# Cross-attention, layer norms and a ternary-weight GELU feed-forward over four batches

A Trainium2 kernel in raw Bass, and a series of changes to it. Each change is traced through the code, then its result is given.

For each of four batches the tensor engine projects the context to queries and keys, forms scores, transposes the normalised input and the probabilities, and accumulates the attention output in the PSUM tensors `ps_e`. The scalar engine does the exponentials, the GELU and the high fp16 halves. The vector engine does the maxima, the low halves, the residuals and the transposes of the feed-forward weights, and the gpsimd engine does most of the normalising of the layer norms and the rounding of the feed-forward weights, which the vector engine then clamps to ternary values. After the four attention steps, `hidden` and `output` run the feed-forward, and `results` adds each output tile to `x_sb`, from which the sync engine stores it. Every dependency between engines is a semaphore count: `ctxT_ready` guards the one context buffer `ctx_sb`, `bank_read` guards the `ps_t` banks, and `y_ready` and `y_done` hand the `ps_e` banks back and forth.

## The inputs

The reference program's inputs, by name, type and shape:

~~~text
x: float32 [4, 512, 512]
ctx_1024: float32 [4, 512, 256]
L0_xattn_Wq: float32 [128, 256]
L0_xattn_bq: float32 [128]
L0_xattn_Wk: float32 [128, 256]
L0_xattn_bk: float32 [128]
L0_ffn_w1: float32 [2048, 512]
L0_ffn_b1: float32 [2048]
L0_ffn_w2: float32 [512, 2048]
L0_ffn_b2: float32 [512]
~~~

## The kernel

This version passes the check below.

~~~python
from contextlib import ExitStack
import concourse.bass as bass
from concourse import mybir
from concourse.alu_op_type import AluOpType as ALU
ACT = mybir.ActivationFunctionType
AX = mybir.AxisListType
F32 = mybir.dt.float32
F16 = mybir.dt.float16
BF16 = mybir.dt.bfloat16
U8 = mybir.dt.uint8
I32 = mybir.dt.int32
U32 = mybir.dt.uint32
LN_SCALE = 2.0 ** 10
PROB_SCALE = 2.0 ** 15
HIDDEN_TOP = 2.0 ** 14
LN_EPS = 1e-5
QUANT_EPS = 1e-8
WARM_UP = 10
ROUND = 1.5 * 2.0 ** 23
def xattn_ffn(nc, x, ctx_in, Wq, bq, Wk, bk, w1, b1, w2, b2, out):
    B, L, D = x.shape
    C = ctx_in.shape[2]
    H = Wq.shape[0]
    F = w1.shape[0]
    P = 128
    NT = L // P
    NC = C // P
    ND = D // P
    NF = F // P
    Q = 4
    R = P // Q
    NCH = 8
    WN = F * D // P
    CH = WN // NCH
    assert ctx_in.shape[1] == L and D == L and H == P and D == ND * P
    with ExitStack() as stack:
        def sb(name, shape, dt=F32):
            return stack.enter_context(nc.sbuf_tensor(name, shape, dt))
        def sem(name):
            return stack.enter_context(nc.semaphore(name))
        x_sb = sb("x_sb", [P, B, NT, D])
        w1_raw = sb("w1_raw", [P, F // R, P])
        w2_raw = sb("w2_raw", [P, D // R, F // Q])
        w1T = sb("w1T", [P, NF, ND // 2, P, 2], F16)
        x2T = sb("x2T", [P, 2, B, ND, L], F16)
        scratch = sb("scratch", [P, 2, NT, D])
        probs = scratch[:, 0]
        xn = scratch[:, 1]
        x2n = sb("x2n", [P, NT, ND // 2, P, 2])
        W_raw = x2n[:, 0:2].rearrange("p a b c s -> p a (b c s)")[:, :, 0:C]
        W_columns = W_raw.rearrange("p s (i k) -> p s k i", k=NC)
        ctx_sb = sb("ctx_sb", [P, L // R, C // Q])
        ctxT = sb("ctxT", [P, NC, L])
        qkT = sb("qkT", [P, 2, L])
        WT = sb("WT", [P, 2, NC, H])
        xnT = sb("xnT", [P, 2, ND, L], F16)
        probsT = sb("probsT", [P, 2, NT, L], F16)
        tern = sb("tern", [P, 2, CH], F16)
        abs_out = sb("abs_out", [P, CH], U8)
        x_out = sb("x_out", [P, D], U8)
        b2_sb = sb("b2_sb", [P, D])
        ident = sb("ident", [P, P])
        b1_rows = sb("b1_rows", [NF, P])
        b1_col = sb("b1_col", [P, NF])
        bqk = sb("bqk", [P, 2])
        h_scale = sb("h_scale", [P, NF])
        h_unscale = sb("h_unscale", [P, NF])
        bound = sb("bound", [P, NF])
        abs_sum = sb("abs_sum", [P, 2, NCH])
        abs_row = sb("abs_row", [P, 2])
        abs_all = sb("abs_all", [P, 2])
        scale = sb("scale", [P, 2])
        inv_scale = sb("inv_scale", [P, 2])
        stats = sb("stats", [P, NT, 6])
        mv = sb("mv", [P, NT, 2])
        var_eps = sb("var_eps", [P, NT])
        neg_mean = sb("neg_mean", [P, NT])
        xsum = sb("xsum", [P, NT])
        xsquare = sb("xsquare", [P, NT])
        rstd = sb("rstd", [P, NT])
        stats2 = sb("stats2", [P, NT, 6])
        mv2 = sb("mv2", [P, NT, 2])
        var_eps2 = sb("var_eps2", [P, NT])
        neg_mean2 = sb("neg_mean2", [P, NT])
        rstd2 = sb("rstd2", [P, NT])
        minus_half = sb("minus_half", [P, NT])
        row_max = sb("row_max", [P, NT])
        row_sum = sb("row_sum", [P, NT])
        row_inv = sb("row_inv", [P, NT])
        w1_flat = w1_raw[:].rearrange("p a b -> p (a b)")
        w2T = w1_flat[:, 0:WN // 2].bitcast(BF16).rearrange("p (k e) -> p k e", k=NF)
        gT_hi = w1_flat[:, WN // 2:WN].bitcast(F16).rearrange("p (k t) -> p k t", k=NF)
        gT_lo = scratch[:].rearrange("p a b c -> p (a b c)").bitcast(F16).rearrange("p (k t) -> p k t", k=NF)
        ps_t = [stack.enter_context(nc.psum_tensor(f"ps_t{i}", [P, L], F32)) for i in range(4)]
        ps_e = [stack.enter_context(nc.psum_tensor(f"ps_e{i}", [P, L], F32)) for i in range(4)]
        W_here, b1_here, bqk_here = sem("W_here"), sem("b1_here"), sem("bqk_here")
        ctx_here = sem("ctx_here")
        x_here = sem("x_here")
        w_here = [[sem(f"w{m + 1}_here{h}") for h in range(2)] for m in range(2)]
        b2_here, out_done = sem("b2_here"), sem("out_done")
        ident_zero, ident_done = sem("ident_zero"), sem("ident_done")
        neg_mean_done = sem("neg_mean_done")
        ln_step, rstd_done, xn_done = sem("ln_step"), sem("rstd_done"), sem("xn_done")
        ln2_step, rstd2_done, x2n_done = sem("ln2_step"), sem("rstd2_done"), sem("x2n_done")
        scaled, rounded = sem("scaled"), sem("rounded")
        probs_done = sem("probs_done")
        b2_added = sem("b2_added")
        abs_all_done = sem("abs_all_done")
        WT_ready, b1T_ready = sem("WT_ready"), sem("b1T_ready")
        ctxT_ready, qk_ready, scores_ready = sem("ctxT_ready"), sem("qk_ready"), sem("scores_ready")
        xnT_ready, probsT_ready, attn_ready = sem("xnT_ready"), sem("probsT_ready"), sem("attn_ready")
        x2T_ready, hidden_ready, y_ready = sem("x2T_ready"), sem("hidden_ready"), sem("y_ready")
        WT_done, qkT_done = sem("WT_done"), sem("qkT_done")
        exp_done, abs_done = sem("exp_done"), sem("abs_done")
        xsum_done, xsquare_done = sem("xsum_done"), sem("xsquare_done")
        probsT_hi_done, xnT_hi_done, x2T_hi_done = sem("probsT_hi_done"), sem("xnT_hi_done"), sem("x2T_hi_done")
        gelu_done, gT_hi_done = sem("gelu_done"), sem("gT_hi_done")
        stats_done, mv_done = sem("stats_done"), sem("mv_done")
        stats2_done, mv2_done = sem("stats2_done"), sem("mv2_done")
        max_done, inv_done, x2_done, y_done = sem("max_done"), sem("inv_done"), sem("x2_done"), sem("y_done")
        abs_row_done, scale_done, inv_scale_done = sem("abs_row_done"), sem("scale_done"), sem("inv_scale_done")
        tern_done, turned_done = sem("tern_done"), sem("turned_done")
        bound_step, h_scale_done, w2T_done = sem("bound_step"), sem("h_scale_done"), sem("w2T_done")
        b1_col_done = sem("b1_col_done")
        minus_half_done, zeros_done = sem("minus_half_done"), sem("zeros_done")
        bank_read = [sem(f"bank_read{j}") for j in range(4)]
        LAST = B - 1
        def n_xn(b):
            return 3 * b - 1 if b else 0
        def n_probs(b):
            return n_xn(b) + 1
        def n_x2(b):
            return n_probs(b + 1) + 1 if b < LAST else AFTER_A + GROUPS
        AFTER_A = n_probs(LAST) + 2
        GROUPS = NF // 4
        def n_hidden(b, g):
            first = isinstance(b, int) and b == 0
            return AFTER_A + g if first else AFTER_A + GROUPS * b + 1 + g
        BY_DVE = 2
        BY_ACT = 3
        W1_PLAN = [[[], [], [], [], []], [[], [], [], [], []], [[], [0, 1], [2], [], []], [[], [3, 4], [5], [6], [7]]]
        def chunk_views(m, c):
            if m == 0:
                src = w1_raw[:].rearrange("p (q k) e -> p q k e", q=Q)[:, :, 2 * c:2 * c + 2]
                dst = w1T[:, 2 * c:2 * c + 2].rearrange("p k h f s -> p (k h f s)").bitcast(U32).rearrange(
                    "p (k h q r) -> p q (k h) r", k=2, h=ND // 2, q=Q)
            else:
                src = w2_raw[:].rearrange("p e (k c) -> p e k c", c=R)[:, :, 2 * c:2 * c + 2]
                dst = w2T[:, 2 * c:2 * c + 2].rearrange("p k (e r) -> p e k r", r=R)
            return src, dst
        def whole_view(m, c):
            src, _ = chunk_views(m, c)
            return src.bitcast(F16 if m == 0 else BF16)[:, :, :, 0:src.shape[-1]]
        def chunk_shape(m, flat):
            if m == 0:
                return flat.rearrange("p (q k e) -> p q k e", q=Q, k=2)
            return flat.rearrange("p (e k c) -> p e k c", k=2, c=R)
        X2_AFTER = [1] * LAST + [NT - 2]
        x_tiles = x.rearrange("b (t p) d -> b p t d", p=P)
        ctx_view = ctx_in.rearrange("b (tb r) (q c) -> b q r tb c", r=R, q=Q)
        out_tiles = out.rearrange("b (t p) d -> b p t d", p=P)
        w_views = [w1.rearrange("(fb r) (q d) -> q r fb d", r=R, q=Q), w2.rearrange("(eb r) (q f) -> q r eb f", r=R, q=Q)]
        b1_view = b1.rearrange("(q k c) -> k q c", q=Q, k=NF)
        raws = [w1_raw, w2_raw]
        block = stack.enter_context(nc.Block())
        @block.sync
        def _(sp):
            def load_ctx(b):
                if b:
                    sp.wait_ge(ctxT_ready, b)
                for q in range(Q):
                    sp.dma_start(ctx_sb[q * R:(q + 1) * R], ctx_view[b, q]).then_inc(ctx_here, 16)
            def load_x(b):
                if b:
                    sp.wait_ge(x_here, 16 * b)
                sp.dma_start(x_sb[:, b], x_tiles[b]).then_inc(x_here, 16)
            def load_w(m, h):
                n = raws[m].shape[1] // 2
                for q in range(Q):
                    sp.dma_start(raws[m][q * R:(q + 1) * R, h * n:(h + 1) * n, :],
                                 w_views[m][q, :, h * n:(h + 1) * n, :]).then_inc(w_here[m][h], 16)
            load_ctx(0)
            load_x(0)
            sp.dma_start(bqk[:, 0:1], bq.rearrange("(p a) -> p a", a=1)).then_inc(bqk_here, 16)
            sp.dma_start(bqk[:, 1:2], bk.rearrange("(p a) -> p a", a=1)).then_inc(bqk_here, 16)
            load_ctx(1)
            load_x(1)
            load_w(0, 0)
            load_ctx(2)
            load_w(0, 1)
            load_x(2)
            load_ctx(3)
            load_x(3)
            load_w(1, 0)
            sp.dma_start(b2_sb[:], b2.rearrange("(a d) -> a d", a=1).to_broadcast([P, D])).then_inc(b2_here, 16)
            load_w(1, 1)
            with sp.Fori(0, B) as b:
                for t in range(NT):
                    sp.wait_ge(y_done, NT * b + t + 1)
                    sp.dma_start(out_tiles[b, :, t], x_sb[:, b, t]).then_inc(out_done, 16)
            sp.wait_ge(out_done, 16 * B * NT)
        @block.gpsimd
        def _(pool):
            def inverse_std(b, mv_t, ready, ve, nm, step_done, r, r_done):
                pool.wait_ge(ready, NT * b + NT)
                nc.gpsimd.tensor_scalar(ve[:], mv_t[:, :, 1], LN_EPS, None, ALU.add).then_inc(step_done, 1)
                nc.gpsimd.tensor_scalar(nm[:], mv_t[:, :, 0], -1.0, None, ALU.mult).then_inc(step_done, 1)
                pool.wait_ge(step_done, 2 * b + 2)
                nc.gpsimd.tensor_tensor(r[:], ve[:], minus_half[:], ALU.pow).then_inc(r_done, 1)
                pool.wait_ge(r_done, b + 1)
            def mean_of_sums(b):
                pool.wait_ge(xsum_done, NT * (b - BY_ACT + 1))
                nc.gpsimd.tensor_scalar(neg_mean[:], xsum[:], -1.0 / D, 1.0, ALU.mult, ALU.mult).then_inc(neg_mean_done, 1)
            def inverse_std_of_sums(b):
                n = b - BY_ACT
                pool.wait_ge(xsquare_done, NT * (n + 1))
                nc.gpsimd.tensor_scalar(var_eps[:], xsquare[:], 1.0 / D, LN_EPS, ALU.mult, ALU.add).then_inc(ln_step, 1)
                pool.wait_ge(ln_step, 2 * BY_ACT + n + 1)
                nc.gpsimd.tensor_tensor(rstd[:], var_eps[:], minus_half[:], ALU.pow).then_inc(rstd_done, 1)
                pool.wait_ge(rstd_done, b + 1)
            def layernorm(b):
                if b < BY_ACT:
                    inverse_std(b, mv, mv_done, var_eps, neg_mean, ln_step, rstd, rstd_done)
                else:
                    inverse_std_of_sums(b)
                if b:
                    pool.wait_ge(xnT_ready, ND * b)
                for t in range(NT if b else BY_DVE):
                    nc.gpsimd.tensor_scalar(xn[:, t], x_sb[:, b, t], neg_mean[:, t:t + 1], rstd[:, t:t + 1],
                                            ALU.add, ALU.mult).then_inc(xn_done, 1)
            def layernorm2(b):
                inverse_std(b, mv2, mv2_done, var_eps2, neg_mean2, ln2_step, rstd2, rstd2_done)
                if b:
                    pool.wait_ge(x2T_ready, ND * b)
                else:
                    pool.wait_ge(WT_ready, 1)
                for t in range(NT):
                    nc.gpsimd.tensor_scalar(x2n[:, t].rearrange("p h (q c) s -> p q h (c s)", q=Q),
                                            x_sb[:, b, t].rearrange("p (q h c) -> p q h c", q=Q, h=ND // 2),
                                            neg_mean2[:, t:t + 1], rstd2[:, t:t + 1],
                                            ALU.add, ALU.mult).then_inc(x2n_done, 1)
            def normalise_probs(b):
                for t in range(NT):
                    pool.wait_ge(inv_done, NT * b + t + 1)
                    nc.gpsimd.tensor_scalar(probs[:, t], probs[:, t], row_inv[:, t:t + 1], PROB_SCALE,
                                            ALU.mult, ALU.mult).then_inc(probs_done, 1)
            def add_b2(b):
                if b == 0:
                    pool.wait_ge(b2_here, 16)
                for t in range(NT):
                    pool.wait_ge(x2n_done, NT * b + t + 1)
                    nc.gpsimd.tensor_tensor(x_sb[:, b, t], x_sb[:, b, t], b2_sb[:], ALU.add).then_inc(b2_added, 1)
            def weight_total(m):
                pool.wait_ge(abs_row_done, m + 1)
                nc.gpsimd.partition_all_reduce(abs_all[:, m:m + 1], abs_row[:, m:m + 1], P,
                                               bass.bass_isa.ReduceOp.add).then_inc(abs_all_done, 1)
            def round_weights(m, chunks):
                pool.wait_ge(inv_scale_done, m + 1)
                for c in chunks:
                    src, _ = chunk_views(m, c)
                    nc.gpsimd.tensor_scalar(src, src, inv_scale[:, m:m + 1], ROUND, ALU.mult,
                                            ALU.add).then_inc(scaled, 1)
                    pool.wait_ge(scaled, NCH * m + c + 1)
                    nc.gpsimd.tensor_scalar(whole_view(m, c), src, -ROUND, 1.0, ALU.add,
                                            ALU.mult).then_inc(rounded, 1)
            def unscale(c):
                pool.wait_ge(turned_done, NCH + c + 1)
                for k in (2 * c, 2 * c + 1):
                    nc.gpsimd.tensor_scalar(w2T[:, k], w2T[:, k], h_unscale[:, k:k + 1], 1.0,
                                            ALU.mult, ALU.mult).then_inc(w2T_done, 1)
            nc.gpsimd.memset(ident[:], 0.0).then_inc(ident_zero, 1)
            pool.wait_ge(ident_zero, 1)
            nc.gpsimd.affine_select(out=ident[:], in_=ident[:], compare_op=ALU.not_equal, fill=1.0, base=0,
                                    pattern=[[-1, P]], channel_multiplier=1).then_inc(ident_done, 1)
            pool.wait_ge(minus_half_done, 1)
            layernorm(0)
            normalise_probs(0)
            for b in range(B):
                if BY_ACT <= b + 1 < B:
                    mean_of_sums(b + 1)
                if b < LAST:
                    normalise_probs(b + 1)
                if b == 1:
                    weight_total(0)
                if b < LAST:
                    layernorm(b + 1)
                if b == 1:
                    round_weights(0, (0, 1, 2, 3))
                elif b == 2:
                    round_weights(0, (4, 5, 6, 7))
                elif b == LAST:
                    weight_total(1)
                    round_weights(1, range(NCH))
                layernorm2(b)
            for c in range(NCH):
                unscale(c)
            for b in range(B):
                add_b2(b)
        @block.tensor
        def _(pe):
            def project(b, e_free):
                pe.wait_ge(ctxT_ready, b + 1)
                for s in range(2):
                    e_free(s)
                    for k in range(NC):
                        mm = nc.tensor.matmul(ps_e[s][:], WT[:, s, k], ctxT[:, k], start=(k == 0), stop=(k == NC - 1))
                    mm.then_inc(qk_ready, 1)
            def scores(b, e_free):
                pe.wait_ge(qkT_done, 2 * b + 2)
                for t in range(NT):
                    if t >= 2:
                        e_free(t)
                    nc.tensor.matmul(ps_e[t][:], qkT[:, 0, t * P:(t + 1) * P], qkT[:, 1], start=True,
                                     stop=True).then_inc(scores_ready, 1)
            def turn_probs(b):
                pe.wait_ge(probs_done, NT * b + NT)
                for j in range(NT):
                    pe.wait_ge(bank_read[j], n_probs(b))
                    for t in range(NT):
                        mm = nc.tensor.transpose(ps_t[j][:, t * P:(t + 1) * P], probs[:, t, j * P:(j + 1) * P], ident[:])
                    mm.then_inc(probsT_ready, 1)
            def turn_xn(b):
                pe.wait_ge(xn_done, NT * b + NT)
                for j in range(ND):
                    if b:
                        pe.wait_ge(bank_read[j], n_xn(b))
                    for t in range(NT):
                        mm = nc.tensor.transpose(ps_t[j][:, t * P:(t + 1) * P], xn[:, t, j * P:(j + 1) * P], ident[:])
                    mm.then_inc(xnT_ready, 1)
            def turn_x2n(b):
                pe.wait_ge(x2n_done, NT * b + NT)
                for j in range(ND):
                    pe.wait_ge(bank_read[j], n_x2(b))
                    for t in range(NT):
                        mm = nc.tensor.transpose(ps_t[j][:, t * P:(t + 1) * P], x2n[:, t, j // 2, :, j % 2], ident[:])
                    mm.then_inc(x2T_ready, 1)
            def attend(b, free, tiles=range(NT)):
                for t in tiles:
                    free(t)
                    for n, (u, v) in enumerate(((0, 0), (0, 1), (1, 0))):
                        for j in range(NT):
                            if t == 0 and n == 0:
                                if j == 0:
                                    pe.wait_ge(xnT_hi_done, ND * b + ND)
                                pe.wait_ge(probsT_hi_done, NT * b + j + 1)
                            if t == 0 and n == 1:
                                pe.wait_ge(bank_read[j], n_probs(b) + 1)
                            if t == 0 and n == 2:
                                pe.wait_ge(bank_read[j], n_xn(b) + 1)
                            mm = nc.tensor.matmul(ps_e[t][:], xnT[:, u, j, t * P:(t + 1) * P], probsT[:, v, j],
                                                  start=(n == 0 and j == 0), stop=(n == 2 and j == NT - 1))
                    mm.then_inc(attn_ready, 1)
            def step(b):
                def e_free(t):
                    if b:
                        pe.wait_ge(x2_done, NT * b - NT + t + 1)
                    else:
                        pe.wait_ge(exp_done, t + 1)
                turn_xn(b)
                if b < LAST:
                    project(b + 1, e_free)
                turn_probs(b)
                if b < LAST:
                    scores(b + 1, e_free)
                    def e_free(t):
                        pe.wait_ge(exp_done, NT * b + NT + t + 1)
                attend(b, e_free, range(X2_AFTER[b] + 1))
                if b > 0:
                    turn_x2n(b - 1)
                attend(b, e_free, range(X2_AFTER[b] + 1, NT))
            def hidden(b, g, first_weights=False):
                for t in range(4):
                    if first_weights and t % 2 == 0:
                        pe.wait_ge(turned_done, 2 * g + t // 2 + 1)
                    pe.wait_ge(bank_read[t], n_hidden(b, g))
                    for v in range(2):
                        for j in range(ND):
                            mm = nc.tensor.matmul(ps_t[t][:], w1T[:, g * 4 + t, j // 2, :, j % 2], x2T[:, v, b, j],
                                                  start=(v == 0 and j == 0), stop=(v == 1 and j == ND - 1))
                    mm.then_inc(hidden_ready, 1)
            def output(b, free, first_weights=False):
                for t in range(NT):
                    free(t)
                    for k in range(NF):
                        if t == 0 and first_weights:
                            pe.wait_ge(w2T_done, k + 1)
                        if t == 0:
                            pe.wait_ge(bank_read[k % 4], n_hidden(b, k // 4) + 1)
                        for part in (gT_hi, gT_lo):
                            mm = nc.tensor.matmul(ps_e[t][:], part[:, k, t * P:(t + 1) * P], w2T[:, k],
                                                  start=(k == 0 and part is gT_hi), stop=(k == NF - 1 and part is gT_lo))
                    mm.then_inc(y_ready, 1)
            pe.wait_ge(zeros_done, 1)
            for _ in range(WARM_UP):
                nc.tensor.matmul(ps_e[0][:], tern[:, 0, 0:P], tern[:, 0, 0:L], start=True, stop=True)
            pe.wait_ge(ident_done, 1)
            pe.wait_ge(W_here, 16 * 2)
            for s in range(2):
                for k in range(NC):
                    mm = nc.tensor.transpose(ps_e[2][:, (2 * s + k) * P:(2 * s + k + 1) * P],
                                             W_columns[:, s, k], ident[:])
            mm.then_inc(WT_ready, 1)
            pe.wait_ge(b1_here, 16)
            nc.tensor.transpose(ps_e[3][:, 0:NF], b1_rows[:], ident[0:NF, 0:NF]).then_inc(b1T_ready, 1)
            pe.wait_ge(WT_done, 1)
            project(0, lambda s: None)
            scores(0, lambda t: pe.wait_ge(b1_col_done, 1))
            for b in range(B):
                step(b)
            with pe.Fori(0, GROUPS) as g:
                hidden(0, g, first_weights=True)
            output(0, lambda t: pe.wait_ge(x2_done, NT * LAST + t + 1), first_weights=True)
            turn_x2n(LAST)
            with pe.Fori(1, B) as b:
                with pe.Fori(0, GROUPS) as g:
                    hidden(b, g)
                output(b, lambda t: pe.wait_ge(y_done, NT * b - NT + t + 1))
        @block.scalar
        def _(act):
            def copy_qk(b):
                for s in range(2):
                    act.wait_ge(qk_ready, 2 * b + s + 1)
                    nc.scalar.activation(qkT[:, s], ps_e[s][:], ACT.Identity,
                                         bias=bqk[:, s:s + 1]).then_inc(qkT_done, 1)
            def exps(b):
                for t in range(NT):
                    act.wait_ge(max_done, NT * b + t + 1)
                    nc.scalar.activation(probs[:, t], ps_e[t][:], ACT.Exp, bias=row_max[:, t:t + 1],
                                         accum_out=row_sum[:, t:t + 1]).then_inc(exp_done, 1)
            def high_probs(b):
                for j in range(NT):
                    act.wait_ge(probsT_ready, NT * b + j + 1)
                    nc.scalar.copy(probsT[:, 0, j], ps_t[j][:]).then_inc(probsT_hi_done, 1)
            def high_ln(ready, b, dst, done):
                for j in range(ND):
                    act.wait_ge(ready, ND * b + j + 1)
                    nc.scalar.mul(dst(j), ps_t[j][:], LN_SCALE).then_inc(done, 1)
            def sum_x(b):
                act.wait_ge(x_here, 16 * b + 16)
                if b > BY_ACT:
                    act.wait_ge(xsquare_done, NT * (b - BY_ACT))
                for t in range(NT):
                    if t:
                        act.wait_ge(xsum_done, NT * (b - BY_ACT) + t)
                    nc.scalar.activation(x_out[:], x_sb[:, b, t], ACT.Identity,
                                         accum_out=xsum[:, t:t + 1]).then_inc(xsum_done, 1)
            def sum_squares(b):
                act.wait_ge(neg_mean_done, b - BY_ACT + 1)
                for t in range(NT):
                    if t:
                        act.wait_ge(xsquare_done, NT * (b - BY_ACT) + t)
                    nc.scalar.activation(x_out[:], x_sb[:, b, t], ACT.Square, bias=neg_mean[:, t:t + 1],
                                         accum_out=xsquare[:, t:t + 1]).then_inc(xsquare_done, 1)
            def sum_abs(m, chunks=range(NCH)):
                flat = raws[m][:].rearrange("p a b -> p (a b)")
                for c in chunks:
                    if c % (NCH // 2) == 0:
                        act.wait_ge(w_here[m][c // (NCH // 2)], 16 * Q)
                    if m or c:
                        act.wait_ge(abs_done, NCH * m + c)
                    nc.scalar.activation(abs_out[:], flat[:, c * CH:(c + 1) * CH], ACT.Abs,
                                         accum_out=abs_sum[:, m, c:c + 1]).then_inc(abs_done, 1)
            def step(b):
                high_ln(xnT_ready, b, lambda j: xnT[:, 0, j], xnT_hi_done)
                if b == 1:
                    sum_abs(0, (4, 5, 6))
                if BY_ACT <= b + 1 < B:
                    sum_x(b + 1)
                if b < LAST:
                    copy_qk(b + 1)
                high_probs(b)
                if b == 1:
                    sum_abs(0, [7])
                if b < LAST:
                    exps(b + 1)
                if BY_ACT <= b + 1 < B:
                    sum_squares(b + 1)
                if b == LAST:
                    sum_abs(1, range(4, NCH))
                if b > 0:
                    high_ln(x2T_ready, b - 1, lambda j: x2T[:, 0, b - 1, j], x2T_hi_done)
                if b == 0:
                    sum_abs(0, range(4))
                elif b == 2:
                    sum_abs(1, range(4))
            def gelus(b, g):
                for pair in range(2):
                    for t in (2 * pair, 2 * pair + 1):
                        act.wait_ge(hidden_ready, NF * b + 4 * g + t + 1)
                        nc.scalar.activation(ps_t[t][:], ps_t[t][:], ACT.Gelu, scale=1.0 / LN_SCALE,
                                             bias=b1_col[:, bass.ds(4 * g + t, 1)]).then_inc(gelu_done, 1)
                    for t in (2 * pair, 2 * pair + 1):
                        act.wait_ge(gelu_done, NF * b + 4 * g + t + 1)
                        nc.scalar.activation(gT_hi[:, 4 * g + t], ps_t[t][:], ACT.Identity,
                                             scale=h_scale[:, bass.ds(4 * g + t, 1)]).then_inc(gT_hi_done, 1)
            act.dma_start(W_raw[:, 0, :], Wq).then_inc(W_here, 16)
            act.dma_start(W_raw[:, 1, :], Wk).then_inc(W_here, 16)
            act.dma_start(b1_rows[:].rearrange("k (q c) -> k q c", q=Q), b1_view).then_inc(b1_here, 16)
            act.wait_ge(WT_ready, 1)
            nc.scalar.copy(WT[:].rearrange("p s k h -> p (s k h)"), ps_e[2][:]).then_inc(WT_done, 1)
            act.wait_ge(bqk_here, 16 * 2)
            copy_qk(0)
            exps(0)
            for b in range(B):
                step(b)
            act.wait_ge(turned_done, NCH)
            act.wait_ge(h_scale_done, 1)
            gelus(0, 0)
            with act.Fori(1, GROUPS) as g:
                gelus(0, g)
            high_ln(x2T_ready, LAST, lambda j: x2T[:, 0, LAST, j], x2T_hi_done)
            with act.Fori(1, B) as b:
                with act.Fori(0, GROUPS) as g:
                    gelus(b, g)
        @block.vector
        def _(dve):
            def turn_ctx(b):
                dve.wait_ge(ctx_here, 16 * Q * (b + 1))
                if b:
                    dve.wait_ge(qk_ready, 2 * b)
                nc.vector.transpose(ctxT[:].rearrange("p k (tb r) -> p tb k r", r=R),
                                    ctx_sb[:].rearrange("p tb (c k) -> p tb k c", c=R)).then_inc(ctxT_ready, 1)
            def low_probs(b, tiles=range(NT)):
                for j in tiles:
                    dve.wait_ge(probsT_hi_done, NT * b + j + 1)
                    nc.vector.tensor_tensor(probsT[:, 1, j], ps_t[j][:], probsT[:, 0, j],
                                            ALU.subtract).then_inc(bank_read[j], 1)
            def low_ln(hi_done, b, hi, lo):
                for j in range(ND):
                    dve.wait_ge(hi_done, ND * b + j + 1)
                    nc.vector.scalar_tensor_tensor(out=lo(j), in0=ps_t[j][:], scalar=LN_SCALE, in1=hi(j),
                                                   op0=ALU.mult, op1=ALU.subtract).then_inc(bank_read[j], 1)
            def low_x2(b):
                low_ln(x2T_hi_done, b, lambda j: x2T[:, 0, b, j], lambda j: x2T[:, 1, b, j])
            def inverse(b, t):
                dve.wait_ge(exp_done, NT * b + t + 1)
                nc.vector.reciprocal(row_inv[:, t:t + 1], row_sum[:, t:t + 1]).then_inc(inv_done, 1)
            def maxima(b, tiles=range(NT)):
                for t in tiles:
                    dve.wait_ge(scores_ready, NT * b + t + 1)
                    nc.vector.tensor_reduce(row_max[:, t:t + 1], ps_e[t][:], AX.X, ALU.max,
                                            negate=True).then_inc(max_done, 1)
                    if t >= 2:
                        inverse(b, t - 2)
            def moments(b):
                dve.wait_ge(x_here, 16 * b + 16)
                for t in range(NT):
                    nc.vector.bn_stats(stats[:, t], x_sb[:, b, t]).then_inc(stats_done, 1)
                for t in range(NT):
                    dve.wait_ge(stats_done, NT * b + t + 1)
                    nc.vector.bn_aggr(mv[:, t], stats[:, t]).then_inc(mv_done, 1)
            def moments2(b, t):
                dve.wait_ge(x2_done, NT * b + t + 1)
                nc.vector.bn_stats(stats2[:, t], x_sb[:, b, t]).then_inc(stats2_done, 1)
            def residual(b, t):
                dve.wait_ge(attn_ready, NT * b + t + 1)
                nc.vector.scalar_tensor_tensor(out=x_sb[:, b, t], in0=ps_e[t][:], scalar=1.0 / (LN_SCALE * PROB_SCALE),
                                               in1=x_sb[:, b, t], op0=ALU.mult, op1=ALU.add).then_inc(x2_done, 1)
            def aggregate2(b):
                for t in range(NT):
                    dve.wait_ge(stats2_done, NT * b + t + 1)
                    nc.vector.bn_aggr(mv2[:, t], stats2[:, t]).then_inc(mv2_done, 1)
            def abs_rows(m):
                dve.wait_ge(abs_done, NCH * (m + 1))
                nc.vector.tensor_reduce(abs_row[:, m:m + 1], abs_sum[:, m], AX.X, ALU.add).then_inc(abs_row_done, 1)
            def quantiser_scale(m):
                dve.wait_ge(abs_all_done, m + 1)
                nc.vector.tensor_scalar(scale[:, m:m + 1], abs_all[:, m:m + 1], 1.0 / (F * D), QUANT_EPS,
                                        ALU.mult, ALU.max).then_inc(scale_done, 1)
                dve.wait_ge(scale_done, m + 1)
                nc.vector.reciprocal(inv_scale[:, m:m + 1], scale[:, m:m + 1]).then_inc(inv_scale_done, 1)
            def quantise(m, c):
                n = NCH * m + c
                _, dst = chunk_views(m, c)
                t_out = tern[:, n % 2] if m == 0 else tern[:, n % 2].bitcast(BF16)
                dve.wait_ge(rounded, n + 1)
                if n >= 2:
                    dve.wait_ge(turned_done, n - 1)
                nc.vector.tensor_scalar(chunk_shape(m, t_out), whole_view(m, c), -1.0, 1.0, ALU.max,
                                        ALU.min).then_inc(tern_done, 1)
                dve.wait_ge(tern_done, n + 1)
                if m == 0:
                    flat = t_out.bitcast(U32).rearrange("p (q n r) -> p q n r", q=Q, r=R)
                else:
                    flat = t_out.rearrange("p (e k c) -> p e k c", k=2, c=R)
                nc.vector.transpose(dst, flat).then_inc(turned_done, 1)
            def end_of_moments2(b):
                moments2(b, NT - 2)
                moments2(b, NT - 1)
                aggregate2(b)
            def step(b):
                low_ln(xnT_hi_done, b, lambda j: xnT[:, 0, j], lambda j: xnT[:, 1, j])
                if 0 < b < LAST:
                    end_of_moments2(b - 1)
                for c in W1_PLAN[b][0]:
                    quantise(0, c)
                low_probs(b, range(NT - 1))
                if b < LAST:
                    maxima(b + 1, [0])
                low_probs(b, [NT - 1])
                if b == LAST:
                    end_of_moments2(b - 1)
                if b < LAST:
                    maxima(b + 1, [1])
                    maxima(b + 1, range(2, NT))
                    inverse(b + 1, NT - 2)
                    inverse(b + 1, NT - 1)
                    if b == 1:
                        abs_rows(0)
                    if b + 1 < BY_ACT:
                        moments(b + 1)
                    if b == 1:
                        turn_ctx(3)
                for t in range(NT):
                    for c in W1_PLAN[b][1 + t]:
                        quantise(0, c)
                    residual(b, t)
                    if b == 1 and t == 0:
                        scale_gelu()
                        quantiser_scale(0)
                    if b == LAST and t == 0:
                        abs_rows(1)
                    if b == LAST and t == 1:
                        quantiser_scale(1)
                    if b and t == X2_AFTER[b]:
                        low_x2(b - 1)
                    if 0 < t < NT - 1:
                        moments2(b, t - 1)
                if b == 0:
                    turn_ctx(2)
            def scale_gelu():
                dve.wait_ge(b1_col_done, 1)
                nc.vector.tensor_scalar(bound[:].bitcast(I32), b1_col[:].bitcast(I32), 0x7FFFFFFF, None,
                                        ALU.bitwise_and).then_inc(bound_step, 1)
                dve.wait_ge(bound_step, 1)
                nc.vector.tensor_scalar(bound[:], bound[:], float(D + 1), None, ALU.add).then_inc(bound_step, 1)
                dve.wait_ge(bound_step, 2)
                nc.vector.tensor_scalar(bound[:].bitcast(I32), bound[:].bitcast(I32), 0x7F800000, None,
                                        ALU.bitwise_and).then_inc(bound_step, 1)
                dve.wait_ge(bound_step, 3)
                nc.vector.tensor_scalar(h_unscale[:], bound[:], 1.0 / HIDDEN_TOP, None, ALU.mult).then_inc(bound_step, 1)
                dve.wait_ge(bound_step, 4)
                nc.vector.reciprocal(h_scale[:], h_unscale[:]).then_inc(h_scale_done, 1)
            def low_gelus(b, g, tiles=range(4)):
                for t in tiles:
                    dve.wait_ge(gT_hi_done, NF * b + 4 * g + t + 1)
                    nc.vector.scalar_tensor_tensor(out=gT_lo[:, 4 * g + t], in0=ps_t[t][:],
                                                   scalar=h_scale[:, bass.ds(4 * g + t, 1)], in1=gT_hi[:, 4 * g + t],
                                                   op0=ALU.mult, op1=ALU.subtract).then_inc(bank_read[t], 1)
            def results(b):
                for t in range(NT):
                    dve.wait_ge(y_ready, NT * b + t + 1)
                    dve.wait_ge(b2_added, NT * b + t + 1)
                    nc.vector.tensor_tensor(x_sb[:, b, t], ps_e[t][:], x_sb[:, b, t], ALU.add).then_inc(y_done, 1)
            nc.vector.memset(tern[:, 0, 0:L], 0.0).then_inc(zeros_done, 1)
            nc.vector.memset(minus_half[:], -0.5).then_inc(minus_half_done, 1)
            turn_ctx(0)
            dve.wait_ge(b1T_ready, 1)
            nc.vector.tensor_copy(b1_col[:], ps_e[3][:, 0:NF]).then_inc(b1_col_done, 1)
            moments(0)
            turn_ctx(1)
            dve.wait_ge(rstd_done, 1)
            for t in range(BY_DVE, NT):
                nc.vector.tensor_scalar(xn[:, t], x_sb[:, 0, t], neg_mean[:, t:t + 1], rstd[:, t:t + 1],
                                        ALU.add, ALU.mult).then_inc(xn_done, 1)
            maxima(0)
            inverse(0, NT - 2)
            inverse(0, NT - 1)
            for b in range(B):
                step(b)
            quantise(1, 0)
            for c in range(1, NCH + 1):
                low_gelus(0, (c - 1) // 2, (0, 1) if c % 2 else (2, 3))
                if c < NCH:
                    quantise(1, c)
                if c == 2:
                    end_of_moments2(LAST)
            results(0)
            low_x2(LAST)
            with dve.Fori(1, B) as b:
                with dve.Fori(0, GROUPS) as g:
                    low_gelus(b, g)
                results(b)
_INS = ["x", "ctx_1024", "L0_xattn_Wq", "L0_xattn_bq", "L0_xattn_Wk", "L0_xattn_bk",
        "L0_ffn_w1", "L0_ffn_b1", "L0_ffn_w2", "L0_ffn_b2"]
def kernel(**inputs):
    import numpy as np
    import concourse.bacc as bacc
    from concourse.bass_utils import run_bass_kernel_spmd
    nc = bacc.Bacc("TRN2", target_bir_lowering=False, num_devices=1)
    arrays, args = {}, []
    for name in _INS:
        a = np.ascontiguousarray(inputs[name])
        arrays[f"in_{name}"] = a
        args.append(nc.dram_tensor(f"in_{name}", a.shape, mybir.dt.from_np(a.dtype), kind="ExternalInput").ap())
    shape = arrays["in_x"].shape
    out = nc.dram_tensor("out", shape, F32, kind="ExternalOutput").ap()
    xattn_ffn(nc, *args, out)
    r = run_bass_kernel_spmd(nc, [arrays], core_ids=[0])
    return r.results[0]["out"]
~~~

## The check

Each version is built for the chip and then run in the instruction-level simulator with its race detector on. The run must end, and the outputs must be finite and agree with the reference within bounds. A version can fail by a data race (a PSUM bank conflict among them), a semaphore race, a deadlock, NaN or inf, wrong values, a read of memory that it has not written, or a refusal by the build. The simulator fills memory that was never written with NaN and refuses most reads of bytes that still belong to an earlier tile.

## Change 1, to the kernel above

This one passes the check and is taken as given; a later change starts from it.

~~~diff
--- before.py
+++ after.py
@@ -378,8 +378,8 @@
                             mm = nc.tensor.matmul(ps_t[t][:], w1T[:, g * 4 + t, j // 2, :, j % 2], x2T[:, v, b, j],
                                                   start=(v == 0 and j == 0), stop=(v == 1 and j == ND - 1))
                     mm.then_inc(hidden_ready, 1)
-            def output(b, free, first_weights=False):
-                for t in range(NT):
+            def output(b, free, first_weights=False, tiles=range(NT)):
+                for t in tiles:
                     free(t)
                     for k in range(NF):
                         if t == 0 and first_weights:
~~~

## Change 2, to the kernel above

This one passes the check and is taken as given; a later change starts from it.

~~~diff
--- before.py
+++ after.py
@@ -155,6 +155,8 @@
             if m == 0:
                 return flat.rearrange("p (q k e) -> p q k e", q=Q, k=2)
             return flat.rearrange("p (e k c) -> p e k c", k=2, c=R)
+        HALVES = (slice(0, D // 2), slice(D // 2, D))
+        LAST_BANKS = (ps_e[NT - 1], ps_e[0])
         X2_AFTER = [1] * LAST + [NT - 2]
         x_tiles = x.rearrange("b (t p) d -> b p t d", p=P)
         ctx_view = ctx_in.rearrange("b (tb r) (q c) -> b q r tb c", r=R, q=Q)
~~~

## Change 3, on top of change 1

This one passes the check and is taken as given; some later changes start from it.

~~~diff
--- before.py
+++ after.py
@@ -647,8 +647,8 @@
                     nc.vector.scalar_tensor_tensor(out=gT_lo[:, 4 * g + t], in0=ps_t[t][:],
                                                    scalar=h_scale[:, bass.ds(4 * g + t, 1)], in1=gT_hi[:, 4 * g + t],
                                                    op0=ALU.mult, op1=ALU.subtract).then_inc(bank_read[t], 1)
-            def results(b):
-                for t in range(NT):
+            def results(b, tiles=range(NT)):
+                for t in tiles:
                     dve.wait_ge(y_ready, NT * b + t + 1)
                     dve.wait_ge(b2_added, NT * b + t + 1)
                     nc.vector.tensor_tensor(x_sb[:, b, t], ps_e[t][:], x_sb[:, b, t], ALU.add).then_inc(y_done, 1)
~~~

## Change 4, on top of change 3

~~~diff
--- before.py
+++ after.py
@@ -155,6 +155,7 @@
             if m == 0:
                 return flat.rearrange("p (q k e) -> p q k e", q=Q, k=2)
             return flat.rearrange("p (e k c) -> p e k c", k=2, c=R)
+        HALVES = (slice(0, D // 2), slice(D // 2, D))
         X2_AFTER = [1] * LAST + [NT - 2]
         x_tiles = x.rearrange("b (t p) d -> b p t d", p=P)
         ctx_view = ctx_in.rearrange("b (tb r) (q c) -> b q r tb c", r=R, q=Q)
@@ -194,11 +195,17 @@
             load_w(1, 0)
             sp.dma_start(b2_sb[:], b2.rearrange("(a d) -> a d", a=1).to_broadcast([P, D])).then_inc(b2_here, 16)
             load_w(1, 1)
-            with sp.Fori(0, B) as b:
-                for t in range(NT):
+            def store(b, tiles):
+                for t in tiles:
                     sp.wait_ge(y_done, NT * b + t + 1)
                     sp.dma_start(out_tiles[b, :, t], x_sb[:, b, t]).then_inc(out_done, 16)
-            sp.wait_ge(out_done, 16 * B * NT)
+            with sp.Fori(0, LAST) as b:
+                store(b, range(NT))
+            store(LAST, range(NT - 1))
+            for n, columns in enumerate(HALVES):
+                sp.wait_ge(y_done, NT * B + n)
+                sp.dma_start(out_tiles[LAST, :, NT - 1, columns], x_sb[:, LAST, NT - 1, columns]).then_inc(out_done, 16)
+            sp.wait_ge(out_done, 16 * (B * NT + 1))
         @block.gpsimd
         def _(pool):
             def inverse_std(b, mv_t, ready, ve, nm, step_done, r, r_done):
@@ -390,6 +397,15 @@
                             mm = nc.tensor.matmul(ps_e[t][:], part[:, k, t * P:(t + 1) * P], w2T[:, k],
                                                   start=(k == 0 and part is gT_hi), stop=(k == NF - 1 and part is gT_lo))
                     mm.then_inc(y_ready, 1)
+            def last_output():
+                pe.wait_ge(y_done, NT * LAST)
+                for columns in HALVES:
+                    for k in range(NF):
+                        for part in (gT_hi, gT_lo):
+                            mm = nc.tensor.matmul(ps_e[NT - 1][:, columns], part[:, k, (NT - 1) * P:NT * P],
+                                                  w2T[:, k, columns], start=(k == 0 and part is gT_hi),
+                                                  stop=(k == NF - 1 and part is gT_lo))
+                    mm.then_inc(y_ready, 1)
             pe.wait_ge(zeros_done, 1)
             for _ in range(WARM_UP):
                 nc.tensor.matmul(ps_e[0][:], tern[:, 0, 0:P], tern[:, 0, 0:L], start=True, stop=True)
@@ -411,10 +427,14 @@
                 hidden(0, g, first_weights=True)
             output(0, lambda t: pe.wait_ge(x2_done, NT * LAST + t + 1), first_weights=True)
             turn_x2n(LAST)
-            with pe.Fori(1, B) as b:
+            with pe.Fori(1, LAST) as b:
                 with pe.Fori(0, GROUPS) as g:
                     hidden(b, g)
                 output(b, lambda t: pe.wait_ge(y_done, NT * b - NT + t + 1))
+            with pe.Fori(0, GROUPS) as g:
+                hidden(LAST, g)
+            output(LAST, lambda t: pe.wait_ge(y_done, NT * LAST - NT + t + 1), tiles=range(NT - 1))
+            last_output()
         @block.scalar
         def _(act):
             def copy_qk(b):
@@ -614,6 +634,8 @@
                 for t in range(NT):
                     for c in W1_PLAN[b][1 + t]:
                         quantise(0, c)
+                    if b == 0 and t == NT - 1:
+                        turn_ctx(2)
                     residual(b, t)
                     if b == 1 and t == 0:
                         scale_gelu()
@@ -626,8 +648,6 @@
                         low_x2(b - 1)
                     if 0 < t < NT - 1:
                         moments2(b, t - 1)
-                if b == 0:
-                    turn_ctx(2)
             def scale_gelu():
                 dve.wait_ge(b1_col_done, 1)
                 nc.vector.tensor_scalar(bound[:].bitcast(I32), b1_col[:].bitcast(I32), 0x7FFFFFFF, None,
@@ -677,10 +697,18 @@
                     end_of_moments2(LAST)
             results(0)
             low_x2(LAST)
-            with dve.Fori(1, B) as b:
+            with dve.Fori(1, LAST) as b:
                 with dve.Fori(0, GROUPS) as g:
                     low_gelus(b, g)
                 results(b)
+            with dve.Fori(0, GROUPS) as g:
+                low_gelus(LAST, g)
+            results(LAST, range(NT - 1))
+            for n, columns in enumerate(HALVES):
+                dve.wait_ge(y_ready, NT * B + n)
+                dve.wait_ge(b2_added, NT * B)
+                nc.vector.tensor_tensor(x_sb[:, LAST, NT - 1, columns], ps_e[NT - 1][:, columns],
+                                        x_sb[:, LAST, NT - 1, columns], ALU.add).then_inc(y_done, 1)
 _INS = ["x", "ctx_1024", "L0_xattn_Wq", "L0_xattn_bq", "L0_xattn_Wk", "L0_xattn_bk",
         "L0_ffn_w1", "L0_ffn_b1", "L0_ffn_w2", "L0_ffn_b2"]
 def kernel(**inputs):
~~~

The change peels off the last batch, computes, adds and stores its last tile in two column halves through `ps_e[NT - 1]`, and moves `turn_ctx(2)` before the last `residual` of `step(0)`. Two things are to be checked: whether the `y_ready`, `y_done` and `out_done` thresholds match the added increments, and whether the tensor engine's writes to `ps_e[NT - 1]` never overlap the vector engine's reads of that bank.

Before `last_output` the tensor engine raises `y_ready` 4 + 4 + 4 + 3 = 15 times, and each half adds one, so `NT * B + n` asks for 16 and 17. The vector engine raises `y_done` 12 + 3 times, then to 16 and 17, the counts the sync engine waits for. The 12 + 3 + 2 stores bring `out_done` to 16 * 17. These thresholds match.

`ps_e[NT - 1]` holds 512 fp32 columns, 2048 bytes per partition: one whole bank. `pe.wait_ge(y_done, NT * LAST)` asks for 12, so batch 2's last tile has been read before the first half is written. That wait stands above `for columns in HALVES:`, and the second half's 32 matmuls follow without another.

The first half's increment makes `y_ready` 16 and releases the vector engine to read columns 0 to 255, while the tensor engine writes columns 256 to 511 on the same partitions. The Trainium skill's page "PSUM — Partial Sum Buffer" states that two engines on one bank and quadrant collide even at disjoint columns, without arbitration. The read and the writes are unordered.

Verdict: it fails with a data race.

Result: the version failed with a data race.

~~~text
PsumBankConflict: PSUM bank conflict (core 0): DVE READ(ps_e3) and the earlier PE WRITE(ps_e3) both use PSUM bank 7, partitions 0-31, and nothing orders them: the earlier instruction is PE instruction #1476 and engine DVE is only synchronized with PE instructions through #1455. Two engines may not access one 2048-byte PSUM bank within the same 32-partition quadrant at the same time, reads included and whether or not their bytes overlap (here partitions 0-127 on PE and 0-127 on DVE): the bank is one single-ported RAM per partition and the hardware does not arbitrate. On trn2 the NEFF runs to completion and NRT reports TRAINIUM_NC_ERROR_TYPE_PSUM_COLLISION (NRT_EXEC_COMPLETED_WITH_ERR, code 1004), a colliding read can return corrupted data and a colliding Activation or DVE write is mostly dropped; measured for every pairing of a PE write, an Activation read or write and a DVE read or write in one block, clean across quadrants and across banks. Order the two with a semaphore wait, or put them on different banks. (neuron-cc's scheduler fences such pairs, in a pass concourse does not run; Tile serializes the accesses to each PSUM bank.)
[cut]
~~~

## Change 5, on top of change 2

~~~diff
--- before.py
+++ after.py
@@ -156,7 +156,6 @@
                 return flat.rearrange("p (q k e) -> p q k e", q=Q, k=2)
             return flat.rearrange("p (e k c) -> p e k c", k=2, c=R)
         HALVES = (slice(0, D // 2), slice(D // 2, D))
-        LAST_BANKS = (ps_e[NT - 1], ps_e[0])
         X2_AFTER = [1] * LAST + [NT - 2]
         x_tiles = x.rearrange("b (t p) d -> b p t d", p=P)
         ctx_view = ctx_in.rearrange("b (tb r) (q c) -> b q r tb c", r=R, q=Q)
@@ -391,6 +390,15 @@
                         for part in (gT_hi, gT_lo):
                             mm = nc.tensor.matmul(ps_e[t][:], part[:, k, t * P:(t + 1) * P], w2T[:, k],
                                                   start=(k == 0 and part is gT_hi), stop=(k == NF - 1 and part is gT_lo))
+                    mm.then_inc(y_ready, 1)
+            def last_output():
+                pe.wait_ge(y_done, NT * LAST)
+                for columns in HALVES:
+                    for k in range(NF):
+                        for part in (gT_hi, gT_lo):
+                            mm = nc.tensor.matmul(ps_e[NT - 1][:, columns], part[:, k, (NT - 1) * P:NT * P],
+                                                  w2T[:, k, columns], start=(k == 0 and part is gT_hi),
+                                                  stop=(k == NF - 1 and part is gT_lo))
                     mm.then_inc(y_ready, 1)
             pe.wait_ge(zeros_done, 1)
             for _ in range(WARM_UP):
@@ -616,6 +624,8 @@
                 for t in range(NT):
                     for c in W1_PLAN[b][1 + t]:
                         quantise(0, c)
+                    if b == 0 and t == NT - 1:
+                        turn_ctx(2)
                     residual(b, t)
                     if b == 1 and t == 0:
                         scale_gelu()
~~~

The change deletes `LAST_BANKS`, defines a function `last_output` on the tensor engine, and adds a `turn_ctx(2)` call before the last `residual` of `step(0)`. Two things are to be checked: whether each `ctxT_ready` count that `load_ctx` and `project` wait for stands for the transpose of its own batch, and whether the definition of `last_output` leaves the `y_ready` counts that `results` waits for unchanged.

`load_ctx(3)` refills `ctx_sb` once `sp.wait_ge(ctxT_ready, b)` sees 3. The vector engine calls `turn_ctx(0)`, `turn_ctx(1)`, the added `turn_ctx(2)`, and again `turn_ctx(2)` under the surviving `if b == 0:` after the loop. The added call is the third increment, so it releases `load_ctx(3)`. The second call waits for `ctx_here` 16 * 4 * 3 = 192 and `qk_ready` 4, both already reached. Only `residual(0, 3)` lies between the calls. The second transpose can therefore read `ctx_sb` while the four transfers of `load_ctx(3)` write it, and count 3 no longer means that batch 2's context has been finished with.

The same call also rewrites `ctxT`, which `project(2)` may read from count 3 on. That is a second fault, further along: `project(2)` stands behind `turn_xn(1)` and its sixteen transposes on the tensor engine.

The `y_ready` increments come from `output(0, ...)` and the looped `output(b, ...)`, 4 + 12 = 16, and `last_output` is a definition, so the thresholds of `results` hold. The unordered read of `ctx_sb` decides.

Verdict: it fails with a data race.

Result: the version failed with a data race.

~~~text
RaceCondition: Single-core race (core 0)
READ(ctx_sb) without proper synchronization with prior op WRITE(ctx_sb) that updates ctx_here to 208, but this READ only waited on ctx_here >= 192. The prior op is SDMA packets on HWDGE queue of SP (qSPDynamicHW) engines 0,1,2,3,4,5,6,7,8,9,10,11,12,13,14,15 (#25 on engine 0).
Prior Instruction I-82 :  SP DMACopy wait:S[ctxT_ready]>=3 out=[dt.float32@ctx_sb_set:[[1024, 32], [64, 16], [1, 64]]] in=[dt.float32@in_ctx_1024_set+393216:[[256, 32], [8192, 16], [1, 64]]] queue=qSPDynamicHW mode=Copy oob_is_err=True cce_op=AluOpType.bypass single_packet=False ant_dge_precooked=True  update:S[ctx_here]+=16
[cut]
~~~

## Change 6, on top of change 3

~~~diff
--- before.py
+++ after.py
@@ -155,6 +155,8 @@
             if m == 0:
                 return flat.rearrange("p (q k e) -> p q k e", q=Q, k=2)
             return flat.rearrange("p (e k c) -> p e k c", k=2, c=R)
+        HALVES = (slice(0, D // 2), slice(D // 2, D))
+        LAST_BANKS = (ps_e[NT - 1], ps_e[0])
         X2_AFTER = [1] * LAST + [NT - 2]
         x_tiles = x.rearrange("b (t p) d -> b p t d", p=P)
         ctx_view = ctx_in.rearrange("b (tb r) (q c) -> b q r tb c", r=R, q=Q)
@@ -194,11 +196,17 @@
             load_w(1, 0)
             sp.dma_start(b2_sb[:], b2.rearrange("(a d) -> a d", a=1).to_broadcast([P, D])).then_inc(b2_here, 16)
             load_w(1, 1)
-            with sp.Fori(0, B) as b:
-                for t in range(NT):
+            def store(b, tiles):
+                for t in tiles:
                     sp.wait_ge(y_done, NT * b + t + 1)
                     sp.dma_start(out_tiles[b, :, t], x_sb[:, b, t]).then_inc(out_done, 16)
-            sp.wait_ge(out_done, 16 * B * NT)
+            with sp.Fori(0, LAST) as b:
+                store(b, range(NT))
+            store(LAST, range(NT - 1))
+            for n, columns in enumerate(HALVES):
+                sp.wait_ge(y_done, NT * B + n)
+                sp.dma_start(out_tiles[LAST, :, NT - 1, columns], x_sb[:, LAST, NT - 1, columns]).then_inc(out_done, 16)
+            sp.wait_ge(out_done, 16 * (B * NT + 1))
         @block.gpsimd
         def _(pool):
             def inverse_std(b, mv_t, ready, ve, nm, step_done, r, r_done):
@@ -390,6 +398,15 @@
                             mm = nc.tensor.matmul(ps_e[t][:], part[:, k, t * P:(t + 1) * P], w2T[:, k],
                                                   start=(k == 0 and part is gT_hi), stop=(k == NF - 1 and part is gT_lo))
                     mm.then_inc(y_ready, 1)
+            def last_output():
+                for half, columns in enumerate(HALVES):
+                    pe.wait_ge(y_done, NT * LAST + half)
+                    for k in range(NF):
+                        for part in (gT_hi, gT_lo):
+                            mm = nc.tensor.matmul(LAST_BANKS[half][:, columns], part[:, k, (NT - 1) * P:NT * P],
+                                                  w2T[:, k, columns], start=(k == 0 and part is gT_hi),
+                                                  stop=(k == NF - 1 and part is gT_lo))
+                    mm.then_inc(y_ready, 1)
             pe.wait_ge(zeros_done, 1)
             for _ in range(WARM_UP):
                 nc.tensor.matmul(ps_e[0][:], tern[:, 0, 0:P], tern[:, 0, 0:L], start=True, stop=True)
@@ -411,10 +428,14 @@
                 hidden(0, g, first_weights=True)
             output(0, lambda t: pe.wait_ge(x2_done, NT * LAST + t + 1), first_weights=True)
             turn_x2n(LAST)
-            with pe.Fori(1, B) as b:
+            with pe.Fori(1, LAST) as b:
                 with pe.Fori(0, GROUPS) as g:
                     hidden(b, g)
                 output(b, lambda t: pe.wait_ge(y_done, NT * b - NT + t + 1))
+            with pe.Fori(0, GROUPS) as g:
+                hidden(LAST, g)
+            output(LAST, lambda t: pe.wait_ge(y_done, NT * LAST - NT + t + 1), tiles=range(NT - 1))
+            last_output()
         @block.scalar
         def _(act):
             def copy_qk(b):
@@ -614,6 +635,8 @@
                 for t in range(NT):
                     for c in W1_PLAN[b][1 + t]:
                         quantise(0, c)
+                    if b == 0 and t == NT - 1:
+                        turn_ctx(2)
                     residual(b, t)
                     if b == 1 and t == 0:
                         scale_gelu()
@@ -626,8 +649,6 @@
                         low_x2(b - 1)
                     if 0 < t < NT - 1:
                         moments2(b, t - 1)
-                if b == 0:
-                    turn_ctx(2)
             def scale_gelu():
                 dve.wait_ge(b1_col_done, 1)
                 nc.vector.tensor_scalar(bound[:].bitcast(I32), b1_col[:].bitcast(I32), 0x7FFFFFFF, None,
@@ -677,10 +698,18 @@
                     end_of_moments2(LAST)
             results(0)
             low_x2(LAST)
-            with dve.Fori(1, B) as b:
+            with dve.Fori(1, LAST) as b:
                 with dve.Fori(0, GROUPS) as g:
                     low_gelus(b, g)
                 results(b)
+            with dve.Fori(0, GROUPS) as g:
+                low_gelus(LAST, g)
+            results(LAST, range(NT - 1))
+            for n, columns in enumerate(HALVES):
+                dve.wait_ge(y_ready, NT * B + n)
+                dve.wait_ge(b2_added, NT * B)
+                nc.vector.tensor_tensor(x_sb[:, LAST, NT - 1, columns], LAST_BANKS[n][:, columns],
+                                        x_sb[:, LAST, NT - 1, columns], ALU.add).then_inc(y_done, 1)
 _INS = ["x", "ctx_1024", "L0_xattn_Wq", "L0_xattn_bq", "L0_xattn_Wk", "L0_xattn_bk",
         "L0_ffn_w1", "L0_ffn_b1", "L0_ffn_w2", "L0_ffn_b2"]
 def kernel(**inputs):
~~~

The change peels off the last batch, handles its last tile in two column halves through `ps_e[NT - 1]` and `ps_e[0]`, and moves `turn_ctx(2)` before the last `residual` of `step(0)`. Two things are to be checked: whether `last_output` writes each bank of `LAST_BANKS` only after `results` has read its earlier contents, and whether the `y_ready`, `y_done` and `out_done` thresholds match the added increments.

Half 0 of `last_output` waits for `y_done` 12 and writes `ps_e[3]`; the twelfth increment is the addition of batch 2's last tile, which reads `ps_e[3]`. Half 1 waits for 13 and writes `ps_e[0]`; the thirteenth is `results(LAST, range(NT - 1))` at t = 0, which reads `ps_e[0]`. That addition needs `y_ready` 13, raised by `output(LAST, ...)` ahead of `last_output`, so no circle closes. While `ps_e[0]` is refilled, the vector engine reads `ps_e[1]`, `ps_e[2]` and the first half in `ps_e[3]`, each a separate 2048-byte bank. Every write follows the read of its bank.

`y_ready` counts 12 + 3 + 2, so the halves wait rightly for 16 and 17. `y_done` counts the same, and the sync engine's waits for 16 and 17 follow the two half additions. The 17 stores give `out_done` 16 * (16 + 1).

`turn_ctx(2)` is still called once, since the old call is deleted. Its `qk_ready` 4 comes from `project(1)`, which the tensor engine issues before `attend(0)`, so `residual(0, 3)` can follow it.

Verdict: it passes the check.

Result: the version passed the check.
